# A change to a kernel

A Trainium2 kernel in raw Bass. Each change is traced through the code before it is run; then its result is given, and at the end why.

## The inputs

From the reference program:

~~~python
kernel_name = 'mk_sandwich_d1_jaxref_r8_4fcaf9'
~~~

The reference program's inputs, by name, type and shape:

~~~text
L0_attn_x: float32 [32, 256, 128]
L0_attn_in_proj_w: float32 [128, 512]
L0_attn_conv_w: float32 [256, 1, 3]
L0_attn_conv_b: float32 [256]
L0_attn_x_proj_w: float32 [256, 288]
L0_attn_dt_proj_w: float32 [256, 256]
L0_attn_dt_proj_b: float32 [256]
L0_attn_out_proj_w: float32 [256, 128]
L0_attn_A_log: float32 [256, 16]
L0_attn_D_param: float32 [256]
L0_ffn_gate_w: float32 [16, 128]
L0_ffn_Wg: float32 [16, 256, 128]
L0_ffn_Wu: float32 [16, 256, 128]
L0_ffn_Wd: float32 [16, 128, 256]
L0_ffn_Ws_g: float32 [256, 128]
L0_ffn_Ws_u: float32 [256, 128]
L0_ffn_Ws_d: float32 [128, 256]
~~~

## The kernel

This version passes the check below. Parts that the changes do not touch are left out, as marked.

~~~python
from contextlib import ExitStack
import numpy as np
import concourse.bass as bass
from concourse import mybir
F32 = mybir.dt.float32
BF16 = mybir.dt.bfloat16
ALU = mybir.AluOpType
ACT = mybir.ActivationFunctionType
AX = mybir.AxisListType
P = 128
EPS = 1e-5
LOG = "natural_log"
LOG_EXP = "natural_log_exp_and_others"
def build(nc, a, out):
    B, S, DM = a["x"].shape
    TOK = B * S
    TILES = TOK // P
    DI = a["w_z"].shape[1]
    H2 = DI // P
    NG = DI // 64
    NSP = 8
    PAIRS = B // 2
    N = 2 * S
    CH = N // P
    STEPS = H2 * 4
    ITEMS = 2 * STEPS
    SPI = 2
    x_v = a["x"].rearrange("b (c p) d -> p (b c) d", p=P)
    out_v = out.rearrange("b (c p) d -> p (b c) d", p=P)
    bc_rows = nc.dram_tensor("bc_rows", (2, 32, N), F32, kind="Internal").ap()
    with ExitStack() as top:
        def sb(name, shape, dt=F32, ctx=top):
            return ctx.enter_context(nc.sbuf_tensor(name, shape, dt))
        def sem(name, ctx=top):
            return ctx.enter_context(nc.semaphore(name))
        X = sb("X", [P, TILES, DM])
        ident = sb("ident", [P, P])
# ... lines 38 to 43 left out
        O = xhT[:, :, 0:S].rearrange("p b (c d) -> p b c d", d=DM)
        x_back = [sem(f"x_back{i}") for i in range(2)]
        mamba(nc, a, X, xhT, O, ident, stats, mv, lnv, rstd, eps, x_v, bc_rows, x_back,
              dict(B=B, S=S, DM=DM, TILES=TILES, DI=DI, H2=H2, NG=NG, NSP=NSP, PAIRS=PAIRS, N=N,
                   CH=CH, STEPS=STEPS, ITEMS=ITEMS, SPI=SPI))
        experts(nc, a, X, O, xhT, ident, eps, out_v, x_back, dict(B=B, S=S, DM=DM, TILES=TILES))
def mamba(nc, a, X, xhT, O, ident, stats, mv, lnv, rstd, eps, x_v, bc_rows, x_back, k):
    B, S, DM, TILES, DI, H2, NG = (k[n] for n in ("B", "S", "DM", "TILES", "DI", "H2", "NG"))
    NSP, PAIRS, N, CH, STEPS, ITEMS, SPI = (
        k[n] for n in ("NSP", "PAIRS", "N", "CH", "STEPS", "ITEMS", "SPI"))
# ... lines 54 to 56 left out
    with ExitStack() as ctx:
        def sb(name, shape, dt=F32):
            return ctx.enter_context(nc.sbuf_tensor(name, shape, dt))
# ... lines 60 to 67 left out
        w_out = sb("w_out", [P, 2, DM])
# ... lines 69 to 75 left out
        uz = sb("uz", [P, 2, 4, N])
        dd = sb("dd", [P, 2, H2, N])
        delta, absx = dd[:, 0], dd[:, 1]
        relux = sb("relux", [P, H2, N])
        logx = sb("logx", [P, H2, N])
        dup = sb("dup", [P, 2, 2, H2, 2, N])
        bcf = sb("bcf", [32, N])
        b_dup = sb("b_dup", [P, 2, NSP, N])
        c_dup = X[:].rearrange("p (k t) d -> p k (t d)", k=2).rearrange("p k (s n) -> p k s n", s=NSP)
        states = sb("states", [P, RING, SPI, N])
        da = ctx.enter_context(nc.psum_tensor("da", [P, 3, SPI, N], F32))
        yp = ctx.enter_context(nc.psum_tensor("yp", [P, N], F32))
        mp = ctx.enter_context(nc.psum_tensor("mp", [P, N], F32))
        xh = dup[:, 1, 0].rearrange("p h g (c d) -> p (h g) c d", d=DM)
# ... lines 90 to 94 left out
        tp = da[:, 0:2].rearrange("p k s n -> p (k s) n")
# ... lines 96 to 119 left out
        tp_ready = sem("tp_ready")
# ... lines 121 to 141 left out
        c_in = [[sem(f"c_in{i}{half}") for half in range(2)] for i in range(2)]
        dup_in = [[sem(f"dup_in{i}{h}") for h in range(H2)] for i in range(2)]
        block = ctx.enter_context(nc.Block())
        DELTA0, DELTA1, BC, OUT, Z0, Z1, CONV0, CONV1 = range(8)
        BEFORE = (CONV0, CONV1, DELTA0, DELTA1, BC, Z0, Z1)
        before = BEFORE.index
        def place(n, stage):
            if is_at(n, 0):
                return 9 + stage - (stage > OUT)
            if is_at(n, PAIRS - 1):
                return 8 * n + 6
            return 8 * n + 8 + stage
        def over_pairs(eng, body):
            body(0, 0, 0, True, False)
            with eng.Fori(0, (PAIRS - 4) // 2) as j:
                body(2 * j + 1, 1, j, False, False)
                body(2 * j + 2, 0, j + 1, False, False)
            for n in range(PAIRS - 3, PAIRS):
# ... lines 160 to 166 stand in the diff
        SOFT, SOFT_FIRST, BEFORE_SOFT, AFTER_SOFT = 1, 2, 4, 11
        def on_pool(i):
            return i in ON_POOL
        def pool_c(n, i):
            return POOL_C * n + sum(j <= i for j in ON_POOL)
        def dve_c(n, i):
            return DVE_C * n + i + 1 - sum(j <= i for j in ON_POOL)
        def user_before(i):
            j = i - 1
            while BUFFER[j % ITEMS] != BUFFER[i]:
                j -= 1
            return j
        def soft(m):
            return da[:, SOFT_FIRST if is_at(m, 0) else SOFT]
        def first_columns(v):
            return v.rearrange("p h (b t) -> p (h b) t", b=2)[:, :, 0:1]
# ... lines 183 to 185 left out
        def _(pe):
# ... lines 187 to 211 left out
            def output(m, par, no):
# ... lines 213 to 216 left out
                for c in range(CH):
                    for h in range(H2):
                        last = nc.tensor.matmul(mp[:, c * DM:(c + 1) * DM], uz[:, par, h, c * P:(c + 1) * P],
# ... lines 220 to 244 left out
            def turn(q):
                for n in range(QP * q, QP * q + QP):
                    pe.wait_ge(xh_ready, CH * (n + 1))
                    if n >= 4:
                        pe.wait_ge(tp_free, n - 3)
                    for c in range(CH):
                        last = nc.tensor.transpose(tp[:, n % 4, c * P:(c + 1) * P], xh[:, n % 4, c, :], ident[:])
                    last.then_inc(tp_ready, 1)
# ... lines 253 to 279 left out
            def body(n, par, uses, first, last):
                for s in range(STEPS):
# ... lines 282 to 284 left out
                    if s == OUT:
                        if not first:
# ... lines 287 to 294 left out
                    elif not first:
# ... lines 296 to 300 left out
        def _(act):
# ... lines 302 to 306 left out
            def decays(n, par, uses, first, last, i):
# ... lines 308 to 312 left out
                if not (first and j < 0):
# ... lines 314 to 319 left out
                if (first and j < 0) or i == AFTER_SOFT or not on_pool(j % ITEMS):
                    nc.scalar.activation(first_columns(factors), zeros[:], ACT.Copy)
                src = dup[:, par, 0, h, g, :].rearrange("p (b t) -> p b t", b=2)
                for s in range(SPI):
                    col = (2 * h + g) * NSP + s0 + s
                    ins = nc.scalar.activation(factors[:, s, :].rearrange("p (b t) -> p b t", b=2)[:, :, 1:S], src[:, :, 1:S],
                                               ACT.Exp, scale=decay[:, col:col + 1])
                ins.then_inc(da_ready, 1)
            def evacuate(stage, m, par, no):
# ... lines 329 to 332 left out
                elif stage in (Z0, Z1):
                    last = nc.scalar.activation(uz[:, par, stage - Z0, :], mp[:], ACT.Copy)
# ... lines 335 to 338 left out
                elif stage == OUT:
                    last = nc.scalar.activation(O[:, bass.ds(2 * m, 2)], mp[:].rearrange("p (b c d) -> p b c d", b=2, d=DM),
                                                ACT.Copy)
                last.then_inc(mp_free, 1)
            def negative_exp(m, no):
                act.wait_ge(mp_free, no + 1)
                nc.scalar.activation(absx, absx, ACT.Exp, scale=-1.0).then_inc(sp_exp, 1)
# ... lines 346 to 352 left out
            def softplus(m):
                act.wait_ge(sp_sum, m + 1)
                nc.scalar.activation(delta, soft(m), ACT.Copy, scale=-1.0).then_inc(delta_ready, 1)
            def parts(m, par, uses, no):
# ... lines 357 to 359 left out
                nc.scalar.activation(bcf[:], mp[0:32, :], ACT.Copy).then_inc(mp_free, 1)
            def inverse(part, t0, t1):
# ... lines 362 to 364 left out
                nc.scalar.activation(rstd[:, t0:t1], lnv[:, t0:t1], ACT.Exp, scale=-0.5).then_inc(rstd_ready, 1)
            def turned(q):
                for n in range(QP * q, QP * q + QP):
                    act.wait_ge(tp_ready, n + 1)
                    nc.scalar.activation(xhT[:, 2 * n:2 * n + 2, 1:S + 1], tp[:, n % 4, :].rearrange("p (b t) -> p b t", b=2),
                                         ACT.Copy).then_inc(tp_free, 1)
# ... lines 371 to 384 left out
            nc.scalar.activation(w_delta[:], wp[:, :, 0:DI], ACT.Copy).then_inc(wd_ready, 1)
# ... lines 386 to 402 left out
            def body(n, par, uses, first, last):
                nxt = uses + par if not isinstance(n, int) else (n + 1) // 2
                for s in range(STEPS):
                    for i in (2 * s, 2 * s + 1):
                        decays(n, par, uses, first, last, i)
# ... lines 408 to 410 left out
                    if s == 0:
# ... lines 412 to 414 left out
                        else:
                            evacuate(CONV1, n + 1, 1 - par, 8 if first else 8 * n + 7)
                            act.wait_ge(mp_free, 9 if first else 8 * n + 8)
                            nc.scalar.activation(uz[:, par, :, :], uz[:, par, :, :], ACT.Silu).then_inc(silu_done, 1)
                        nc.scalar.preload_act_table_set(LOG_EXP)
                    elif s == OUT + 1:
                        if not first:
# ... lines 422 to 441 left out
        def _(pool):
            def times_c(n, par, uses, i):
# ... lines 444 to 447 left out
                nc.gpsimd.tensor_tensor(states[:, i % RING], states[:, i % RING], c_dup[:, par, s0:s0 + SPI, :], ALU.mult
                                        ).then_inc(hc_pool, 1)
            nc.gpsimd.memset(ident[:], 0.0).then_inc(id_zero, 1)
            pool.wait_ge(id_zero, 1)
            nc.gpsimd.affine_select(out=ident[:], in_=ident[:], compare_op=ALU.not_equal, fill=1.0,
# ... lines 453 to 456 left out
            def body(n, par, uses, first, last):
                for i in range(ITEMS):
# ... lines 459 to 463 left out
                    if i % 2 == 0 and not (first and i < RING):
                        pool.wait_ge(sum_done, STEPS * n + (i - RING) // 2 + 1)
                    nc.gpsimd.tensor_tensor(states[:, i % RING], b_dup[:, par, s0:s0 + SPI, :],
                                            dup[:, par, 1, h, g, :].unsqueeze(1).broadcast_to([P, SPI, N]),
                                            ALU.mult).then_inc(dbu_ready, 1)
                    if on_pool((i - LAG) % ITEMS):
                        if i >= LAG:
                            times_c(n, par, uses, i - LAG)
                        elif not first:
                            times_c(n - 1, 1 - par, 0, i - LAG + ITEMS)
            over_pairs(pool, body)
            for i in ON_POOL:
# ... lines 476 to 478 left out
        def _(dve):
            def times_c(n, par, i):
                s0 = item(i)[1]
                dve.wait_ge(scan_done, ITEMS * n + i + 1)
                nc.vector.tensor_tensor(states[:, i % RING], da[:, BUFFER[i]], c_dup[:, par, s0:s0 + SPI, :], ALU.mult
# ... lines 484 to 487 left out
            def inputs(m, par):
                dve.wait_ge(delta_ready, m + 1)
                nc.vector.scalar_tensor_tensor(dd[:, 1], soft(m), -1.0, uz[:, 1 - par, 2:4, :], ALU.mult, ALU.mult
                                               ).then_inc(du_ready, 1)
            def gate(n, par, h):
# ... lines 493 to 495 left out
                nc.vector.tensor_tensor(uz[:, par, h, :], yp[:], uz[:, par, h, :], ALU.mult).then_inc(gate_done, 1)
# ... lines 497 to 502 left out
            def norm(q):
                for n in range(QP * q, QP * q + QP):
                    if n >= 4:
                        dve.wait_ge(tp_ready, n - 3)
                    for c in range(CH):
                        t = CH * n + c
                        nc.vector.tensor_scalar(xh[:, n % 4, c, :], X[:, t, :], mv[:, t, 0:1], rstd[:, t:t + 1],
                                                ALU.subtract, ALU.mult).then_inc(xh_ready, 1)
# ... lines 511 to 517 left out
            nc.vector.tensor_scalar(w_mean[:], w_mean[:], 1.0 / DM, None, ALU.mult).then_inc(centred, 1)
# ... lines 519 to 522 left out
            nc.vector.tensor_tensor(w_conv[:], conv_rows, w_u.unsqueeze(1).broadcast_to([P, 3, DI]), ALU.mult
                                    ).then_inc(wc_ready, 1)
            dve.wait_ge(id_ready, 1)
            for h in range(H2):
                nc.vector.tensor_scalar(skip_diag[:, h, :], ident[:], dskip[:, h:h + 1], None, ALU.mult).then_inc(skip_ready, 1)
            nc.vector.tensor_scalar(neg_ident[:], ident[:], -1.0, None, ALU.mult).then_inc(skip_ready, 1)
            nc.vector.tensor_tensor(fold[:], ident[:, 0:64], ident[:, 64:P], ALU.add).then_inc(skip_ready, 1)
            dve.wait_ge(rstd_ready, 1)
            norm(0)
            dve.wait_ge(exp_ready, 1)
            nc.vector.tensor_scalar(decay[:], decay[:], -1.0, None, ALU.mult).then_inc(decay_ready, 1)
# ... lines 534 to 537 left out
            norm(1)
            lost(0)
            inputs(0, 0)
            norm(2)
            norm(3)
            def body(n, par, uses, first, last):
                for i in range(ITEMS):
# ... lines 545 to 548 left out
                    nc.vector.tensor_tensor_scan(to.rearrange("p s t -> p (s t)"), factors.rearrange("p s t -> p (s t)"),
                                                 ring.rearrange("p s t -> p (s t)"),
                                                 0.0, ALU.mult, ALU.add).then_inc(scan_done, 1)
                    if i == 0 and not first:
# ... lines 553 to 557 left out
                    if i == 3 and not first:
# ... lines 559 to 570 left out
        def _(sp):
            def spread(m, par, uses):
                rows = bc_rows[par].rearrange("(k s) n -> k s n", k=4)
                def broadcast(dst, first, states, arrived):
                    count = states.stop - states.start
                    for sh in range(2):
                        sp.dma_start(dst[64 * sh:64 * sh + 64, states],
                                     rows[first + sh, states].unsqueeze(0).broadcast_to([64, count, N])
# ... lines 579 to 598 left out
                for half in range(2):
                    broadcast(c_dup[:, par], 0, slice(half * NSP // 2, (half + 1) * NSP // 2), c_in[par][half])
# ... lines 601 to 610 left out
            for i in range(2):
                sp.wait_ge(rows_out[i], 16 * PAIRS // 2)
                sp.wait_ge(b_in[i], 32 * PAIRS // 2)
                for half in range(2):
                    sp.wait_ge(c_in[i][half], 32 * PAIRS // 2)
            for i in range(2):
                half = slice(i * TILES // 2, (i + 1) * TILES // 2)
                sp.wait_ge(hc_dve, DVE_C * (PAIRS - 1 + i))
                sp.wait_ge(hc_pool, POOL_C * (PAIRS - 1 + i))
                sp.dma_start(X[:, half, :], x_v[:, half, :]).then_inc(x_back[i], 16)
def experts(nc, a, X, O, xhT, ident, eps, out_v, x_back, k):
    B, S, DM, TILES = (k[n] for n in ("B", "S", "DM", "TILES"))
    E, F = a["wgT"].shape[1:]
    CAP = int(S * 2.0 / E)
    FH = F // P
    PAIRS, N, CH = B // 2, 2 * S, 2 * S // P
    GB = P // E
    GROUPS = B // GB
    SLOTS = E * CAP
    EG = SLOTS // P
    Y = O
    with ExitStack() as ctx:
        def sb(name, shape, dt=F32, c=ctx):
            return c.enter_context(nc.sbuf_tensor(name, shape, dt))
# ... lines 635 to 638 left out
        mvf = sb("mvf", [P, TILES, 2])
        rstdf = sb("rstdf", [P, TILES])
        gate_wT = sb("gate_wT", [P, E])
        wsgT = sb("wsgT", [P, F])
        wsuT = sb("wsuT", [P, F])
        wsdT = sb("wsdT", [P, FH, DM])
        mask_e = sb("mask_e", [P, E])
        mask_b = sb("mask_b", [P, GB])
        pick_b = sb("pick_b", [P, GB, P], BF16)
        row_t = sb("row_t", [P, S])
        col_t = sb("col_t", [P, 2])
        idx_x = sb("idx_x", [P, GROUPS, SLOTS], BF16)
        slot_i = sb("slot_i", [P, EG, GROUPS, GB])
        slot_w = sb("slot_w", [P, EG, GROUPS, GB])
        def normed(dve, dst, t):
            return nc.vector.tensor_scalar(dst, X[:, bass.ds(t, 1), :], mvf[:, bass.ds(t, 1), 0], rstdf[:, bass.ds(t, 1)],
                                           ALU.subtract, ALU.mult)
# ... lines 656 to 661 stand in the diff
            lno = sb("lno", [P, 2, TILES], c=c)
# ... lines 663 to 669 stand in the diff
            gp, up = ps("gp", [P, FH, N], c), ps("up", [P, FH, N], c)
            top = sb("top", [P, TILES], c=c)
            den = sb("den", [P, TILES], c=c)
            scores = sb("scores", [P, 2, B, E], c=c)
            rest = sb("rest", [P, GROUPS, 2, S], c=c)
            L = sb("L", [P, TILES, E], c=c)
            best = sb("best", [P, GROUPS, CAP], c=c)
            best_i = sb("best_i", [P, GROUPS, CAP], mybir.dt.uint32, c=c)
            best_f = sb("best_f", [P, GROUPS, CAP], c=c)
            w_x = sb("w_x", [P, GROUPS, SLOTS], c=c)
            sp_t = [tp[:, g // 2, S * (g % 2):S * (g % 2) + S] for g in range(GROUPS)]
            sl = lp[:, 0:GROUPS * 2 * EG * GB].rearrange("p (g w e b) -> p g w e b", g=GROUPS, w=2, e=EG)
            me = mask_e[:].unsqueeze(2).broadcast_to([P, E, CAP])
            soft, exp_done, sc_ready, turned_s, found, taken, spread, expanded, w_expanded, sl_ready, sl_out = sems(
                c, "soft", "exp_done", "sc_ready", "turned_s", "found", "taken", "spread", "expanded", "w_expanded",
                "sl_ready", "sl_out")
            wf_loaded, ones_set, masks_ready, iota_ready, copied = sems(
                c, "wf_loaded", "ones_set", "masks_ready", "iota_ready", "copied")
            so_ready, mo_ready, lo_ready, ro_ready, on_ready, x0_ready = sems(
                c, "so_ready", "mo_ready", "lo_ready", "ro_ready", "on_ready", "x0_ready")
            sx_ready, mx_ready, lx_ready, rx_ready, x_ready = sems(c, "sx_ready", "mx_ready", "lx_ready", "rx_ready", "x_ready")
            comb_ready, xf_ready, tp_ready, hT_ready, lp_ready, lp_free = sems(
                c, "comb_ready", "xf_ready", "tp3_ready", "hT_ready", "lp_ready", "lp_free")
            gp_ready, gl_ready, up_ready, hs_ready, yp_ready, yp_free = sems(
                c, "gp_ready", "gl_ready", "up_ready", "hs_ready", "yp_ready", "yp_free")
            block = c.enter_context(nc.Block())
            EARLY = (PAIRS - 1) // 3
            def hT(n):
                return xhT[:, 2 * n:2 * n + 2, 0:S]
            @block.sync
            def _(sp):
                for tile, name in ((gate_wT, "gate_wT"), (wsgT, "wsgT"), (wsuT, "wsuT"), (wsdT, "wsdT")):
                    sp.dma_start(tile[:], a[name]).then_inc(wf_loaded, 16)
# ... lines 703 to 715 stand in the diff
                nc.gpsimd.memset(mask_b[:], 1.0).then_inc(ones_set, 1)
                nc.gpsimd.iota(i_t[:], pattern=[[1, S]], base=0, channel_multiplier=0).then_inc(iota_ready, 1)
                nc.gpsimd.iota(i_p[:], pattern=[[P, 2]], base=0, channel_multiplier=1).then_inc(iota_ready, 1)
                pool.wait_ge(ones_set, 2)
                nc.gpsimd.affine_select(out=mask_b[:], in_=mask_b[:], compare_op=ALU.is_ge, fill=0.0, base=0,
                                        pattern=[[-E, GB]], channel_multiplier=1).then_inc(masks_ready, 1)
                pool.wait_ge(masks_ready, 1)
                nc.gpsimd.affine_select(out=mask_b[:], in_=mask_b[:], compare_op=ALU.is_ge, fill=0.0, base=E - 1,
                                        pattern=[[E, GB]], channel_multiplier=-1).then_inc(masks_ready, 1)
                for n in range(GB):
                    if n:
                        pool.wait_ge(masks_ready, n + 2)
                    nc.gpsimd.affine_select(out=mask_e[:], in_=mask_e[:], compare_op=ALU.not_equal, fill=1.0,
                                            base=-E * n, pattern=[[-1, E]], channel_multiplier=1).then_inc(masks_ready, 1)
                for g in range(1, G4):
                    residual(g)
                for g in range(GROUPS):
                    pool.wait_ge(found, GROUPS * (CAP // 8 - 1) + g + 1)
                    nc.gpsimd.tensor_tensor(w_x[:, g].rearrange("p (e c) -> p e c", e=E), me,
                                            best[:, g].unsqueeze(1).broadcast_to([P, E, CAP]), ALU.mult).then_inc(w_expanded, 1)
            @block.scalar
            def _(act):
                def inverse(g, var, r, l, l_ready, r_ready):
                    gs = slice(g * GT, (g + 1) * GT)
                    nc.scalar.activation(lno[:, l, gs], var[:, gs], ACT.Ln, scale=1.0 / P, bias=eps[:, 0:1]).then_inc(l_ready, 1)
                    act.wait_ge(l_ready, g + 1)
                    nc.scalar.activation(r[:, gs], lno[:, l, gs], ACT.Exp, scale=-0.5).then_inc(r_ready, 1)
                def inverse_o(g):
                    act.wait_ge(mo_ready, g + 1)
                    inverse(g, var_o[:], rstdo, 0, lo_ready, ro_ready)
# ... lines 746 to 751 stand in the diff
                def gelu(m, h):
                    act.wait_ge(gp_ready, FH * m + h + 1)
                    if m:
                        act.wait_ge(hs_ready, FH * (m - 1) + h + 1)
                    nc.scalar.activation(gl[:, h], gp[:, h], ACT.Gelu).then_inc(gl_ready, 1)
                def evacuate(m):
                    act.wait_ge(yp_ready, m + 1)
                    nc.scalar.activation(Y[:, 2 * m:2 * m + 2], yp[:].rearrange("p (b c d) -> p b c d", b=2, d=DM),
                                         ACT.Copy).then_inc(yp_free, 1)
                nc.scalar.preload_act_table_set(LOG_EXP)
# ... lines 762 to 767 stand in the diff
                    if n % GP == 1 and g < G4 - 1:
                        nc.scalar.preload_act_table_set(LOG_EXP)
# ... lines 770 to 775 stand in the diff
                    if n > 3 and n % 3 == 1:
                        evacuate(n // 3 - 1)
                evacuate(EARLY - 1)
                for m in range(EARLY, PAIRS):
                    gelu(m, 0)
                    if m > EARLY:
                        evacuate(m - 1)
                    gelu(m, 1)
                    if m == EARLY:
                        act.wait_ge(soft, 2)
                        nc.scalar.activation(L[:], L[:], ACT.Exp).then_inc(exp_done, 1)
                evacuate(PAIRS - 1)
                act.wait_ge(yp_free, PAIRS)
            @block.vector
            def _(dve):
                combined = iter(range(1, 100))
                def deviations(g, source, s_ready):
# ... lines 793 to 797 left out
                def statistics_o(g):
                    gs, _, d_ap = deviations(g, lambda t: O[:, t // 2, t % 2, :], so_ready)
                    nc.vector.tensor_tensor(var_o[:, gs], st[:, gs, 2], st[:, gs, 5], ALU.add)
                    nc.vector.tensor_tensor(d_ap, st[:, gs, 1], st[:, gs, 4], ALU.subtract).then_inc(comb_ready, 1)
                    dve.wait_ge(comb_ready, next(combined))
                    nc.vector.scalar_tensor_tensor(d_ap, d_ap, P / 4, d_ap, ALU.mult, ALU.mult).then_inc(comb_ready, 1)
                    dve.wait_ge(comb_ready, next(combined))
                    nc.vector.tensor_tensor(var_o[:, gs], var_o[:, gs], d_ap, ALU.add).then_inc(mo_ready, 1)
                def statistics_x(g):
                    if g:
                        dve.wait_ge(x_ready, GP * g)
                    else:
                        dve.wait_ge(x0_ready, GT)
                    gs, s_ap, d_ap = deviations(g, lambda t: X[:, t, :], sx_ready)
                    nc.vector.tensor_tensor(s_ap, st[:, gs, 1], st[:, gs, 4], ALU.add)
                    nc.vector.tensor_tensor(mvf[:, gs, 1], st[:, gs, 2], st[:, gs, 5], ALU.add)
                    nc.vector.tensor_tensor(d_ap, st[:, gs, 1], st[:, gs, 4], ALU.subtract).then_inc(comb_ready, 1)
                    dve.wait_ge(comb_ready, next(combined))
                    nc.vector.tensor_scalar(mvf[:, gs, 0], s_ap, 0.5, None, ALU.mult).then_inc(mx_ready, 1)
                    nc.vector.scalar_tensor_tensor(d_ap, d_ap, P / 4, d_ap, ALU.mult, ALU.mult).then_inc(comb_ready, 1)
                    dve.wait_ge(comb_ready, next(combined))
# ... lines 819 to 832 stand in the diff
                        dve.wait_ge(yp_ready, m)
                    for h in range(FH):
                        dve.wait_ge(up_ready, FH * m + h + 1)
                        dve.wait_ge(gl_ready, FH * m + h + 1)
                        nc.vector.tensor_tensor(hs[:, h], gl[:, h], up[:, h], ALU.mult).then_inc(hs_ready, 1)
                def round_of(r, g):
                    src = sp_t[g] if r == 0 else rest[:, g, (r - 1) % 2, :]
                    if r == 0:
                        dve.wait_ge(turned_s, g - g % 2 + 2)
                    else:
                        dve.wait_ge(taken, GROUPS * (r - 1) + g + 1)
                    b8 = best[:, g, 8 * r:8 * r + 8]
                    nc.vector.max(b8, src).then_inc(found, 1)
                    dve.wait_ge(found, GROUPS * r + g + 1)
                    nc.vector.max_index(best_i[:, g, 8 * r:8 * r + 8], b8, src).then_inc(spread, 1)
                    if r < CAP // 8 - 1:
                        nc.vector.match_replace(rest[:, g, r % 2, :], b8, src, -1.0).then_inc(taken, 1)
                statistics_o(0)
                dve.wait_ge(iota_ready, 2)
                nc.vector.tensor_copy(row_t[:], i_t[:]).then_inc(copied, 1)
                nc.vector.tensor_copy(col_t[:], i_p[:]).then_inc(copied, 1)
                dve.wait_ge(ro_ready, 1)
                dve.wait_ge(x_back[0], 16)
                for t in range(GT):
# ... lines 857 to 880 stand in the diff
                nc.vector.tensor_tensor(L[:], L[:], top[:].unsqueeze(2).broadcast_to(wide), ALU.subtract).then_inc(soft, 1)
                products(EARLY)
                dve.wait_ge(exp_done, 1)
                nc.vector.tensor_reduce(den[:], L[:], AX.X, ALU.add).then_inc(soft, 1)
                dve.wait_ge(soft, 3)
                nc.vector.reciprocal(den[:], den[:]).then_inc(soft, 1)
                dve.wait_ge(soft, 4)
                lv = L[:].rearrange("p (b c) e -> p c b e", c=2)
                dv = den[:].rearrange("p (b c) -> p c b", c=2)
                for h in range(2):
                    nc.vector.tensor_tensor(scores[:, h], lv[:, h], dv[:, h].unsqueeze(2).broadcast_to([P, B, E]),
                                            ALU.mult).then_inc(sc_ready, 1)
                rounds = CAP // 8
                for r in range(rounds):
                    products(EARLY + 1 + r)
                    for g in range(GROUPS):
                        round_of(r, g)
                products(EARLY + 1 + rounds)
                n = rounds * GROUPS
                dve.wait_ge(spread, n)
                nc.vector.tensor_copy(best_f[:], best_i[:]).then_inc(spread, 1)
                dve.wait_ge(spread, n + 1)
                for g in range(GROUPS):
                    nc.vector.tensor_tensor(idx_x[:, g].rearrange("p (e c) -> p e c", e=E), me,
                                            best_f[:, g].unsqueeze(1).broadcast_to([P, E, CAP]), ALU.mult).then_inc(expanded, 1)
                for m in range(EARLY + 2 + rounds, PAIRS):
                    products(m)
                dve.wait_ge(sl_ready, 1)
                nc.vector.tensor_copy(slot_i[:], sl[:, :, 0].rearrange("p g e b -> p e g b")).then_inc(sl_out, 1)
                nc.vector.tensor_copy(slot_w[:], sl[:, :, 1].rearrange("p g e b -> p e g b")).then_inc(sl_out, 1)
                dve.wait_ge(sl_out, 2)
                dve.wait_ge(copied, 3)
            @block.tensor
            def _(pe):
                def turn(n):
                    pe.wait_ge(xf_ready, n + 1)
# ... lines 917 to 930 stand in the diff
                    if m:
                        pe.wait_ge(gl_ready, FH * (m - 1) + h + 1)
                        pe.wait_ge(hs_ready, FH * (m - 1) + h + 1)
                    gv, uv = (v[:, h].rearrange("p (b t) -> p b t", b=2) for v in (gp, up))
                    nc.tensor.matmul(gv, wsgT[:, h * P:(h + 1) * P], hT(m), start=True, stop=True).then_inc(gp_ready, 1)
                    nc.tensor.matmul(uv, wsuT[:, h * P:(h + 1) * P], hT(m), start=True, stop=True).then_inc(up_ready, 1)
                def down(m):
                    pe.wait_ge(hs_ready, FH * m + FH)
                    if m:
                        pe.wait_ge(yp_free, m)
                    for i in range(CH):
                        for h in range(FH):
                            mm = nc.tensor.matmul(yp[:, i * DM:(i + 1) * DM], hs[:, h, i * P:(i + 1) * P], wsdT[:, h, :],
                                                  start=(h == 0), stop=(h == FH - 1))
                    mm.then_inc(yp_ready, 1)
                def turn_scores():
                    pe.wait_ge(sc_ready, 2)
                    for g in range(GROUPS):
                        for h in range(2):
                            mm = nc.tensor.transpose(sp_t[g][:, h * P:(h + 1) * P],
                                                     scores[:, h, g * GB:(g + 1) * GB, :].rearrange("p b e -> p (b e)"), ident[:])
                        mm.then_inc(turned_s, 1)
                def slots():
                    for g in range(GROUPS):
                        for w, (x, mask, ready) in enumerate(((idx_x, pick_b[:, :, 0], expanded), (w_x, mask_b[:], w_expanded))):
                            pe.wait_ge(ready, g + 1)
                            for e in range(EG):
                                mm = nc.tensor.matmul(sl[:, g, w, e, :], x[:, g, e * P:(e + 1) * P], mask, start=True, stop=True)
                    mm.then_inc(sl_ready, 1)
# ... lines 960 to 980 left out
        XG = sb("XG", [P, E, B, CAP])
        WB = 2
        weights = [sb("wg", [P, WB, F]), sb("wu", [P, WB, F]), sb("wd", [P, WB, FH, DM])]
# ... lines 984 to 987 left out
        gather(nc, XG, normed, idx_x, pick_b, col_t, load_weights, k)
        XO = XG[:].rearrange("p (g e) b c -> p g (e b c)", g=EG).rearrange("p g (b d) -> p g b d", d=DM)
        first_out = sb("first_out", [P, 1, B, DM])
# ... lines 991 to 1001 left out
def gather(nc, XG, normed, idx_x, pick_b, col_t, load_weights, k):
    E, B, CAP = XG.shape[1:]
    SLOTS, GB, DM = E * CAP, pick_b.shape[1], k["DM"]
    with ExitStack() as c:
        def sb(name, shape, dt=F32):
            return c.enter_context(nc.sbuf_tensor(name, shape, dt))
        xt = sb("xt", [P, B, 2, DM])
        x_hi, x_lo = sb("x_hi", [P, B, 2, DM], BF16), sb("x_lo", [P, 2, 2, 2, DM], BF16)
# ... lines 1010 to 1012 left out
        xp = c.enter_context(nc.psum_tensor("xp", [P, 2, SLOTS], F32))
# ... lines 1014 to 1023 left out
        def _(pe):
# ... lines 1025 to 1029 left out
            def take(n, par):
# ... lines 1031 to 1034 left out
                for h in range(2):
                    parts = x_hi[:, bass.ds(n, 1), h, :], x_lo[:, par, 0, h, :], x_lo[:, par, 1, h, :]
                    for i, part in enumerate(parts):
                        mm = nc.tensor.matmul(xp[:, par], part, hot[:, par, h, :], start=(h + i == 0), stop=(h + i == 3))
                mm.then_inc(xp_ready, 1)
# ... lines 1040 to 1055 left out
        def _(act):
            def index_copy(n, par):
# ... lines 1058 to 1060 left out
                nc.scalar.activation(ib[:, par], ip[:, par], ACT.Copy).then_inc(ib_ready, 1)
            def high(n):
                act.wait_ge(xt_ready, 2 * n + 2)
                nc.scalar.activation(x_hi[:, bass.ds(n, 1)], xt[:, bass.ds(n, 1)], ACT.Copy).then_inc(hi_ready, 1)
            def middle(n, par):
# ... lines 1066 to 1068 left out
                nc.scalar.activation(x_lo[:, par:par + 1, 0], xt[:, bass.ds(n, 1)], ACT.Copy).then_inc(mid_ready, 1)
            def body(n, par):
# ... lines 1071 to 1076 left out
                nc.scalar.activation(XG[:, :, bass.ds(n, 1), :], xp[:, par].rearrange("p (e c) -> p e c", e=E), ACT.Copy
# ... lines 1078 to 1087 left out
        def _(dve):
            def norms(n):
                for h in range(2):
                    normed(dve, xt[:, bass.ds(n, 1), h, :], 2 * n + h).then_inc(xt_ready, 1)
# ... lines 1092 to 1124 left out
def run_experts(nc, XG, XO, first_out, weights, w_in, load_weights):
    E, B, CAP = XG.shape[1:]
# ... lines 1127 to 1130 left out
    DM = wd.shape[3]
    BT = P // CAP
    EP = P // CAP
    with ExitStack() as c:
        def sb(name, shape):
            return c.enter_context(nc.sbuf_tensor(name, shape, F32))
# ... lines 1137 to 1139 left out
        dp = c.enter_context(nc.psum_tensor("dpx", [P, 2, M], F32))
# ... lines 1141 to 1144 left out
        def _(sp):
            with sp.Fori(0, E // 2 - 1) as j:
# ... lines 1147 to 1151 left out
        def _(pe):
# ... lines 1153 to 1160 left out
            def down(n, par, chunk):
# ... lines 1162 to 1165 left out
                for q in range(M // P):
                    for h in range(FH):
                        mm = nc.tensor.matmul(dp[:, chunk, q * DM:(q + 1) * DM], hx[:, chunk, h, q * P:(q + 1) * P],
                                              wd[:, par, h, :], start=(h == 0), stop=(h == FH - 1))
                mm.then_inc(dp_ready, 1)
# ... lines 1171 to 1180 left out
            with pe.Fori(0, E // 2 - 1) as j:
                expert(2 * j + 1, 1, j + 1)
                expert(2 * j + 2, 0, j + 1)
            expert(E - 1, 1, 0, last=True)
        @block.scalar
        def _(act):
# ... lines 1187 to 1192 left out
            def put_away(n, e, chunk, dst):
                act.wait_ge(dp_ready, 2 * n + chunk + 1)
                for b in range(BT):
                    to = dst[CAP * e:CAP * e + CAP, :, CB * chunk:CB * chunk + CB, :].rearrange(
                        "p g (q b) d -> p (g q) b d", b=BT)[:, :, b, :]
                    ins = nc.scalar.activation(to, dp[CAP * b:CAP * b + CAP, chunk].rearrange("p (q d) -> p q d", d=DM), ACT.Copy)
                ins.then_inc(dp_free, 1)
            def group(g, dst):
                for e in range(EP):
# ... lines 1202 to 1204 left out
                    if not is_at(n, E - 1):
# ... lines 1206 to 1209 left out
            with act.Fori(1, E // EP - 1) as g:
                group(g, XO[:, bass.ds(g - 1, 1)])
            group(E // EP - 1, XO[:, E // EP - 2:E // EP - 1])
            act.wait_ge(dp_free, 2 * E)
        @block.vector
        def _(dve):
            def body(k, par):
                for h in range(FH):
# ... lines 1218 to 1221 left out
                    nc.vector.tensor_tensor(hx[:, par, h], gl[:, h], up[:, h], ALU.mult).then_inc(hx_ready, 1)
            by_two(dve, 2 * E, body)
            dve.wait_ge(hx_ready, FH * 2 * E)
def scatter(nc, X, Y, made, row_t, slot_i, slot_w, eps, out_v, k):
    S, DM, TILES = k["S"], k["DM"], k["TILES"]
    B, EG = k["B"], len(made)
    G4, GB = 4, B // 4
    PB = GB // 2
    AT = GB
    DE = EG // 2
    AE = EG - DE
    slot_ib, slot_wb = (v[:].rearrange("p e g b -> p e (g b)") for v in (slot_i, slot_w))
    with ExitStack() as c:
        def sb(name, shape):
            return c.enter_context(nc.sbuf_tensor(name, shape, F32))
# ... lines 1237 to 1241 left out
        yp = c.enter_context(nc.psum_tensor("yss", [P, 2, 512], F32))
# ... lines 1243 to 1248 left out
        def _(pe):
            def body(n, par):
# ... lines 1251 to 1254 left out
                for h in range(2):
                    for g in range(EG):
                        mm = nc.tensor.matmul(yp[:, par, h * DM:(h + 1) * DM], put[:, par, g, h * P:(h + 1) * P],
                                              made[g][:, bass.ds(n, 1), :], start=(g == 0), stop=(g == EG - 1))
                mm.then_inc(yp_ready, 1)
            by_two(pe, B, body, 3)
        @block.scalar
        def _(act):
            def places(n, par):
# ... lines 1264 to 1268 left out
                for e in range(AE):
                    act.wait_ge(dist_ready, AE * n + e + 1)
                    ins = nc.scalar.activation(put[:, par, DE + e], dist[:, par, e], ACT.Relu,
                                               scale=neg_w[:, e, bass.ds(n, 1)], bias=slot_wb[:, DE + e, bass.ds(n, 1)])
                ins.then_inc(put_act, 1)
            nc.scalar.preload_act_table_set(LOG)
            nc.scalar.activation(neg_i[:], slot_ib[:, DE:], ACT.Copy, scale=-1.0).then_inc(neg_ready, 1)
            nc.scalar.activation(neg_w[:], slot_wb[:, DE:], ACT.Copy, scale=-1.0).then_inc(neg_ready, 1)
# ... lines 1277 to 1279 left out
            nc.scalar.activation(lnv[:], part[:, 2, :], ACT.Ln, scale=1.0 / P, bias=eps[:, 0:1]).then_inc(ln_ready, 1)
            act.wait_ge(ln_ready, 1)
            nc.scalar.activation(rstd[:], lnv[:], ACT.Exp, scale=-0.5).then_inc(r_ready, 1)
            act.wait_ge(shift_ready, 1)
            for g in range(G4):
                for t in range(2 * GB * (g + 1) - AT, 2 * GB * (g + 1)):
                    yt = Y[:, t // 2, t % 2, :]
                    ins = nc.scalar.activation(yt, yt, ACT.Identity, scale=rstd[:, t:t + 1], bias=shift[:, t:t + 1])
                ins.then_inc(n_act, 1)
            act.wait_ge(n_act, G4)
        @block.vector
        def _(dve):
            def places(n, par):
                if not is_at(n, 0, 1):
                    dve.wait_ge(yp_ready, n - 1)
                for e in range(DE):
                    ins = nc.vector.tensor_scalar(put[:, par, e, :], row_t[:], slot_ib[:, e, bass.ds(n, 1)],
                                                  slot_wb[:, e, bass.ds(n, 1)], ALU.is_equal, ALU.mult)
                ins.then_inc(put_dve, 1)
            def body(n, par):
                dve.wait_ge(yp_ready, n + 1)
                yb = Y[:, bass.ds(n, 1)]
                nc.vector.tensor_tensor(yb, yp[:, par, 0:2 * DM].rearrange("p (c d) -> p c d", c=2), yb, ALU.add
# ... lines 1303 to 1317 left out
            nc.vector.scalar_tensor_tensor(diff, diff, P / 4, diff, ALU.mult, ALU.mult).then_inc(sq_ready, 1)
            dve.wait_ge(sq_ready, 4)
            nc.vector.tensor_tensor(var, var, diff, ALU.add).then_inc(var_ready, 1)
            nc.vector.tensor_scalar(mean[:], total, 0.5, None, ALU.mult).then_inc(sq_ready, 1)
            dve.wait_ge(sq_ready, 5)
            dve.wait_ge(r_ready, 1)
            nc.vector.scalar_tensor_tensor(shift[:], mean[:], -1.0, rstd[:], ALU.mult, ALU.mult).then_inc(shift_ready, 1)
            def norm(g):
                for t in range(2 * GB * g, 2 * GB * (g + 1) - AT):
                    yt = Y[:, t // 2, t % 2, :]
                    nc.vector.tensor_scalar(yt, yt, mean[:, t:t + 1], rstd[:, t:t + 1], ALU.subtract, ALU.mult
                                            ).then_inc(n_dve, 1)
# ... lines 1330 to 1334 left out
            norm(0)
            for g in range(1, G4):
                norm(g)
                add(g - 1)
            add(G4 - 1)
        @block.gpsimd
        def _(pool):
            with pool.Fori(0, G4) as g:
# ... lines 1343 to 1346 left out
        def _(sp):
            with sp.Fori(0, G4) as g:
# ... lines 1349 to 1352 left out
            sp.wait_ge(stored, 16 * G4)
# ... lines 1354 to 1367 left out
def lay_out(inputs):
    i = {n.removeprefix("L0_"): np.asarray(v) for n, v in inputs.items()}
    DI, E, F, D = i["attn_out_proj_w"].shape[0], *i["ffn_Wg"].shape
# ... lines 1371 to 1374 left out
    return {
# ... lines 1376 to 1387 left out
        "gate_wT": np.ascontiguousarray(i["ffn_gate_w"].T),
        "wgT": np.ascontiguousarray(i["ffn_Wg"].transpose(2, 0, 1)),
        "wuT": np.ascontiguousarray(i["ffn_Wu"].transpose(2, 0, 1)),
        "wdT": np.ascontiguousarray(i["ffn_Wd"].reshape(E, D, F // P, P).transpose(3, 0, 2, 1)),
# ... lines 1392 to 1395 left out
~~~

## The check

Each version is built for the chip and then run in the instruction-level simulator with its race detector on. The run must end, and the outputs must be finite and agree with the reference within bounds. A version can fail by a data race, a semaphore race, a deadlock, NaN or inf, wrong values, a read of memory that it has not written, or a refusal by the build. The simulator fills memory that was never written with NaN and refuses most reads of bytes that still belong to an earlier tile. The race detector takes semaphore waits and drains, with what follows from them, as order. Queue order serves between TensorE's matmuls and transposes, except in the row-tile case below; on another engine it does not order a compute instruction's write after an earlier compute instruction's read, whatever the distance. It also counts as data races, when nothing orders them, two engines on one PSUM bank and 32-partition quadrant, reads included; two matmuls from different row tiles of one tiling mode into one bank and quadrant; and two Pool instructions in which different Q7 cores both read or both write the same 16 partitions, the cores being counted from each operand's start partition. A wait on an engine's compute instruction covers its earlier compute instructions. Most reads of SBUF or PSUM bytes last written under another tensor's name are refused, padding included.

## Change 1, to the kernel above

~~~diff
--- before.py
+++ after.py
@@ -160,7 +160,7 @@
                 body(n, n % 2, n // 2, False, n == PAIRS - 1)
         def item(i):
             return i // 8, SPI * (i % 8 // 2), i % 2
-        ON_POOL = (1, 4, 7, 10, 13)
+        ON_POOL = (1, 4, 6, 7, 11, 14)
         POOL_C = len(ON_POOL)
         DVE_C = ITEMS - POOL_C
         BUFFER = (0, 1, 2, 0, 1, 2, 0, 2, 0, 2, 0, 1, 2, 0, 1, 2)
@@ -656,6 +656,8 @@
         with ExitStack() as c:
             G4 = 4
             GP, GT = PAIRS // G4, TILES // G4
+            XF = 4
+            LP = N // (CH * E)
             st = sb("st", [P, TILES, 6], c=c)
             var_o = sb("var_o", [P, TILES], c=c)
             part = sb("part", [P, 2, TILES], c=c)
@@ -663,7 +665,7 @@
             rstdo = sb("rstdo", [P, TILES], c=c)
             i_t = sb("i_t", [P, S], mybir.dt.int32, c=c)
             i_p = sb("i_p", [P, 2], mybir.dt.int32, c=c)
-            xf = sb("xf", [P, 2, CH, DM], c=c)
+            xf = sb("xf", [P, XF, CH, DM], c=c)
             gl = sb("gl", [P, FH, N], c=c)
             hs = sb("hs", [P, FH, N], c=c)
             tp, lp, yp = ps("tp3", [P, 2, N], c), ps("lp3", [P, N], c), ps("yp3", [P, N], c)
@@ -703,13 +705,9 @@
             @block.gpsimd
             def _(pool):
                 def residual(g):
-                    pool.wait_ge(ro_ready, g + 1)
                     pool.wait_ge(x_back[2 * g // G4], 16)
                     for n in range(GP * g, GP * g + GP):
-                        for t in range(CH * n, CH * n + CH):
-                            o = O[:, t // 2, t % 2, :]
-                            nc.gpsimd.tensor_scalar(o, o, rstdo[:, t:t + 1], None, ALU.mult).then_inc(on_ready, 1)
-                        pool.wait_ge(on_ready, CH * (n - GP) + CH)
+                        pool.wait_ge(on_ready, n - GP + 1)
                         gx = X[:, CH * n:CH * n + CH, :].rearrange("p (b c) d -> p b c d", c=2)
                         nc.gpsimd.tensor_tensor(gx, gx, O[:, 2 * n:2 * n + 2], ALU.add).then_inc(x_ready, 1)
                 nc.gpsimd.memset(mask_e[:], 0.0).then_inc(ones_set, 1)
@@ -746,6 +744,12 @@
                 def inverse_x(g):
                     act.wait_ge(mx_ready, 2 * g + 2)
                     inverse(g, mvf[:, :, 1], rstdf, 1, lx_ready, rx_ready)
+                def scaled(n):
+                    act.wait_ge(ro_ready, n // GP + 1)
+                    for t in range(CH * n, CH * n + CH):
+                        o = O[:, t // 2, t % 2, :]
+                        ins = nc.scalar.activation(o, o, ACT.Copy, scale=rstdo[:, t:t + 1])
+                    ins.then_inc(on_ready, 1)
                 def turned(n):
                     act.wait_ge(tp_ready, n + 1)
                     nc.scalar.activation(hT(n), tp[:, n % 2].rearrange("p (b t) -> p b t", b=2), ACT.Copy).then_inc(hT_ready, 1)
@@ -762,6 +766,8 @@
                 inverse_o(0)
                 inverse_x(0)
                 inverse_o(1)
+                for n in range(GP, 2 * GP):
+                    scaled(n)
                 for n in range(PAIRS):
                     g = n // GP
                     turned(n)
@@ -770,6 +776,10 @@
                         inverse_x(g + 1)
                         if g < G4 - 2:
                             inverse_o(g + 2)
+                    if g < G4 - 2 and n % GP > 1:
+                        first = GP * (g + 2) + 2 * (n % GP - 2)
+                        scaled(first)
+                        scaled(first + 1)
                     if n % 3 == 2:
                         for h in range(FH):
                             gelu(n // 3, h)
@@ -819,14 +829,14 @@
                     nc.vector.tensor_tensor(mvf[:, gs, 1], mvf[:, gs, 1], d_ap, ALU.add).then_inc(mx_ready, 1)
                 def norm(n):
                     dve.wait_ge(rx_ready, n // GP + 1)
-                    if n > 1:
-                        dve.wait_ge(tp_ready, n - 1)
+                    if n >= XF:
+                        dve.wait_ge(tp_ready, n - XF + 1)
                     for i in range(CH):
-                        ins = normed(dve, xf[:, n % 2, i, :], CH * n + i)
+                        ins = normed(dve, xf[:, n % XF, i, :], CH * n + i)
                     ins.then_inc(xf_ready, 1)
-                def take_logits(n):
-                    dve.wait_ge(lp_ready, n + 1)
-                    nc.vector.tensor_copy(L[:, CH * n:CH * n + CH, :], lp[:, 0:CH * E].rearrange("p (c e) -> p c e", e=E)
+                def take_logits(half):
+                    dve.wait_ge(lp_ready, LP * (half + 1))
+                    nc.vector.tensor_copy(L[:, CH * LP * half:CH * LP * (half + 1), :], lp[:].rearrange("p (c e) -> p c e", e=E)
                                           ).then_inc(lp_free, 1)
                 def products(m):
                     if m:
@@ -857,24 +867,29 @@
                     nc.vector.scalar_tensor_tensor(X[:, t, :], O[:, t // 2, t % 2, :], rstdo[:, t:t + 1], X[:, t, :],
                                                    ALU.mult, ALU.add).then_inc(x0_ready, 1)
                 statistics_x(0)
+                norm(0)
+                norm(1)
                 statistics_o(1)
-                for n in range(PAIRS):
+                norm(2)
+                norm(3)
+                statistics_o(2)
+                for n in range(GP, PAIRS):
                     g = n // GP
+                    if n % GP == 0:
+                        statistics_x(g)
                     norm(n)
-                    if n:
-                        take_logits(n - 1)
-                    if n > 3 and n % 3 == 1:
+                    if n % 3 == 1:
                         products(n // 3 - 1)
-                    if n % GP == 1 and g < G4 - 1:
-                        statistics_x(g + 1)
-                    if n in (0, 2):
-                        statistics_o(2 + n // 2)
-                    if n == 3:
+                    if n == LP + 1:
+                        take_logits(0)
+                    if n == GP + 1:
+                        statistics_o(3)
+                    if n == GP:
                         dve.wait_ge(masks_ready, 2 + GB)
                         nc.vector.tensor_copy(pick_b[:], mask_b[:].unsqueeze(2).broadcast_to([P, GB, P])).then_inc(copied, 1)
                 products(EARLY - 1)
-                take_logits(PAIRS - 1)
-                dve.wait_ge(lp_free, PAIRS)
+                take_logits(1)
+                dve.wait_ge(lp_free, 2)
                 wide = [P, TILES, E]
                 nc.vector.tensor_reduce(top[:], L[:], AX.X, ALU.max).then_inc(soft, 1)
                 dve.wait_ge(soft, 1)
@@ -917,14 +932,15 @@
                     if n > 1:
                         pe.wait_ge(hT_ready, n - 1)
                     for i in range(CH):
-                        mm = nc.tensor.transpose(tp[:, n % 2, i * P:(i + 1) * P], xf[:, n % 2, i, :], ident[:])
+                        mm = nc.tensor.transpose(tp[:, n % 2, i * P:(i + 1) * P], xf[:, n % XF, i, :], ident[:])
                     mm.then_inc(tp_ready, 1)
                 def logits(n):
                     pe.wait_ge(hT_ready, n + 1)
-                    if n:
-                        pe.wait_ge(lp_free, n)
+                    if n == LP:
+                        pe.wait_ge(lp_free, 1)
                     for i in range(CH):
-                        mm = nc.tensor.matmul(lp[:, i * E:(i + 1) * E], hT(n)[:, i // 2, i % 2 * P:(i % 2 + 1) * P], gate_wT[:],
+                        at = (n % LP * CH + i) * E
+                        mm = nc.tensor.matmul(lp[:, at:at + E], hT(n)[:, i // 2, i % 2 * P:(i % 2 + 1) * P], gate_wT[:],
                                               start=True, stop=True)
                     mm.then_inc(lp_ready, 1)
                 def gate_up(m, h):
~~~

### Trace

1. The hunks.
- H1: `ON_POOL` goes from 5 to 6 items; touches `POOL_C`, `DVE_C`, `hc_pool`, `hc_dve`, `da` slots.
- H2, H3: `XF = 4`, `LP`; `xf` gets 4 slots.
- H4: `residual` loses its scaling and `ro_ready` wait; new `on_ready` count.
- H5 to H7: `scaled(n)` on ScalarE writes `O` in place.
- H8: `norm` uses `n % XF`; `take_logits(half)` reads all of `lp`.
- H9: VectorE order changes; `lp_free` ends at 2.
- H10: `turn` reads `xf[:, n % XF]`; `logits` writes `lp` at `at`.

2. Sizes. `BUFFER` has 16 entries, so ITEMS=16, H2=2. `yp` is one `[P, N]` tile and `da` takes 6 more banks with `mp` the eighth, giving N=512, S=256, CH=4. `c_dup` views `X` as 2×8×512 per partition, so TILES×DM=8192; with DM=128, TILES=64, PAIRS=16, GP=4, GT=16, EARLY=5. `sp_t` fits 4 groups into `tp`; B=32 with GROUPS=4 gives GB=8, E=16, LP=512/64=8. `xf` grows by 4096 bytes per partition; the total cannot be formed.

3. H1, counts. POOL_C=6, DVE_C=10; `pool_c`, `dve_c` and the sync engine's last waits derive from these. The tail `for i in ON_POOL` handles items whose `i + LAG` passes ITEMS; its body and LAG are left out. Item 14 is the new latest pool item.

4. H1, who last read `da[:, BUFFER[i]]`? VectorE's `times_c` reads `da[:, BUFFER[i]]`; Pool's reads `states` and not `da`, so for pool items the scan evidently writes to `states`, and for VectorE items into `da`. `decays` re-zeroes `first_columns(factors)` when `not on_pool(j % ITEMS)`, computed from the tuple. Predecessors: 6→3, 7→5, 8→6, 9→7, 10→8, 11→4, 14→11, 1→14. With 4 and 11 still on Pool, `BEFORE_SOFT, AFTER_SOFT = 4, 11` keep slot 1 free between them; `i == AFTER_SOFT` forces the re-zero. Item 11 moves to Pool: its own placement does not alter who reads slot 1 before it. Item 14 now skips the re-zero: item 11 only reads its factors, whose first columns were zeroed at 11, so they stay zero. Item 1 after 14 likewise. The wait lines in `decays` and the scan are left out.

5. H1, Pool against TensorE on `states`. Pool waits `sum_done` per step before refilling a ring slot. Step 3 holds items 6 and 7, both on Pool now; Pool runs `times_c(i - LAG)` for them at i=6+LAG and 7+LAG. TensorE's waits on `hc_pool`/`hc_dve` and RING are left out, so a cycle cannot be shown; earlier pool items met the same LAG against RING per item, and the refill of slot `i % RING` at even i waits on step `(i-RING)//2`, needing its items' `times_c` done. For an odd pool item 7, that needs 7+LAG < 6+RING; for odd item 11, 11+LAG < 10+RING, the same inequality that items 1, 7, 13 imposed. No tighter bound arises.

6. H4 to H7, `on_ready` values. `scaled` calls in order: 4,5,6,7 before the loop; g=0: n=2 gives first=8 (8,9), n=3 gives 10,11; g=1: n=6 gives 12,13, n=7 gives 14,15. Pair n is increment n-3. `residual` waits `n - GP + 1` = n-3: 1 at n=4, 12 at n=15. The values match. Each increment sits on the last activation, which covers the earlier ones.

7. `scaled` inputs. It waits `ro_ready >= n//GP+1`: 2 after `inverse_o(1)`, 3 after `inverse_o(2)` at loop n=1, 4 after `inverse_o(3)` at n=5; all issued earlier on ScalarE. Is the write to `O` ordered after VectorE's statistics read of `O`? `ro_ready` follows `mo_ready >= g+1`, incremented at the end of `statistics_o(g)`. Group 0 of `O`, read by the `x0_ready` lines, is not scaled. The removed `ro_ready` wait on Pool is carried through `on_ready`. Later ScalarE writes to `Y = O` in `evacuate(m)` follow `yp_ready`, back through `xf_ready`, `rx_ready`, `x_ready` for that pair's group, so Pool's read comes first. Operand check: `ACT.Copy` with a `[P,1]` pointer scale is new; the Trainium skill (ScalarE activation tables) notes Copy gets special operand handling in the back end but takes scale pointers generally; bias is not given here.

8. Deadlock walk. VectorE: so0, x0, sx0, norm0, norm1, so1, norm2, norm3, so2. ScalarE: io0, ix0, io1, scaled 4..7, turned0, turned1, ix1 (needs `mx_ready` 4). norm0..3 need only `rx_ready` 1. VectorE n=4: `statistics_x(1)` waits `x_ready` 4, which needs scaled 4..7: met. ix1, io2 proceed. norm4 waits `tp_ready` 1: met. products(0) at n=4 needs `gl_ready`; gelu(0) comes at ScalarE n=2 after scaled 8,9 and turned2; turn2 needs norm2 and `hT_ready` 1. TensorE's order is left out; every norm now runs no later relative to products than before, except `take_logits`. n=5: so3. ScalarE n=5: ix2 needs sx2, which VectorE issues at n=8, after products(1) at n=7. products(1) waits `yp_ready` 1 and gelu(1), which ScalarE issues at n=5.

9. Order within ScalarE's n=5 trip: `turned(5)`, then `if n % GP == 1 and g < G4 - 1`: `inverse_x(g + 1)` = `inverse_x(2)` with `act.wait_ge(mx_ready, 6)`; only afterwards `if n % 3 == 2: gelu(1, h)`. VectorE at n=7: `n % 3 == 1`, `products(7//3 - 1)` = `products(1)`, with `dve.wait_ge(gl_ready, FH*1 + h + 1)`, needing gelu(1, 0). `mx_ready` increments come only in `statistics_x`, two each: 4 after g=1; 6 needs `statistics_x(2)` at `n % GP == 0`, n=8. So ScalarE waits for VectorE's n=8, and VectorE at n=7 waits for a gelu queued behind that wait. Before the change `statistics_x(2)` stood at n=5, ahead of products(1). Check for g=1: ix1 at ScalarE n=1 needs sx1 at VectorE n=4, issued before products(0); no cycle there. The `preload` line between is no wait. The cycle holds on every schedule.

10. `lp`. `at` runs 0..448+48, ending at 512; one bank. Each matmul has start and stop and nothing accumulates, so clearing bits leaves data. `logits(8)` waits `lp_free` 1 from `take_logits(0)` at VectorE n=9, which waits `lp_ready` 8; both halves are fully written before reading. `L` slices 0:32 and 32:64 cover TILES. This lies past the hang.

11. `xf`. norm(n) rewrites slot n%4 after `tp_ready >= n-3`, the transpose of n-4: n=4 waits 1, n=7 waits 4. Ordered.

12. Weighing. No race appears before VectorE reaches n=7; H1 shows no fault in the printed lines, and the Copy scale operand is a small build risk. The cycle of step 9 between `act.wait_ge(mx_ready, 6)` and `dve.wait_ge(gl_ready, ...)` in `products(1)` is certain given PAIRS=16, GP=4. The forecast is a deadlock.

Verdict before the run: it deadlocks (chance of passing: 4 in 100).

### Result

The version deadlocked.

~~~text
DeadlockException: Deadlock detected!
simulate(): machine quiescent with 34 timeline(s) still parked — deadlock:
  core 0 I-3096: parked on SemWait { wait: SyncWait { sync_type: semaphore, id: 176, ant_name: Some("on_ready"), wait_mode: sem_ge_imm, wait_value: Some(9), wait_reg: None }, receive_overhead_ns: 35 }
  core 0 I-3195: parked on SemWait { wait: SyncWait { sync_type: semaphore, id: 179, ant_name: Some("mx_ready"), wait_mode: sem_ge_imm, wait_value: Some(6), wait_reg: None }, receive_overhead_ns: 8 }
[cut]
~~~

## Trying a fix

Step 9 found this cycle: the `mx_ready` 6 wait is `inverse_x(2)` on ScalarE. `on_ready` 9 is Pool's wait for pair 12, behind it. VectorE's line is cut. The repair issues gelu(1, h) before that wait, keeping the new VectorE order.

~~~diff
--- before.py
+++ after.py
@@ -772,4 +772,7 @@
                     g = n // GP
                     turned(n)
+                    if n % 3 == 2:
+                        for h in range(FH):
+                            gelu(n // 3, h)
                     if n % GP == 1 and g < G4 - 1:
                         nc.scalar.preload_act_table_set(LOG_EXP)
@@ -781,7 +784,4 @@
                         scaled(first)
                         scaled(first + 1)
-                    if n % 3 == 2:
-                        for h in range(FH):
-                            gelu(n // 3, h)
                     if n > 3 and n % 3 == 1:
                         evacuate(n // 3 - 1)
~~~

At n=5 ScalarE issues gelu(1, 0) and gelu(1, 1) first, so `products(1)` finishes and VectorE reaches `statistics_x(2)`. `inverse_x(3)` at n=9 follows gelu(2, h) of n=8, which `products(2)` needs, so it closes no cycle. Counts and space stay. At n=2 the gelus now precede `scaled(8)` and need nothing from it. TensorE's loop is left out, and a race hidden behind the hang is the main risk; passing is likely. Chance of passing: 79 in 100.

The patched version passed the check.

The run confirms that issuing the gelus first ends the hang and that no second fault shows in the simulator; the patched version was not run on a chip. The patch cures the fault and keeps all of the change. It gives up some freedom: `inverse_x(2)` and `inverse_o(3)` now queue behind gelu(1, h), and `scaled(8)` and `scaled(9)` behind gelu(0, h). Only n=5 holds both blocks.

## Why change 1 failed

The rule comes from the code: an engine's queue must not hold a signal behind a wait whose producer stands, on the other engine, after a wait for that signal. ScalarE held the gelus of n=5 that way. In the passing kernel the same ScalarE order was safe because `statistics_x(g + 1)` stood at `n % GP == 1`, n=5, ahead of `products(1)`.

These waits cannot be met in any order, so a chip would hang too (not run); the Trainium skill, "Debugging Trainium Hangs", lists unsatisfiable waits as a cause.

The trace in hindsight. Step 9 decided it, with the right cause.

Step 8 is right about the norms in "every norm now runs no later relative to products than before, except `take_logits`": the printed `products` calls keep their places among the norms, but that sentence leaves out that `statistics_x(g)` moved from n=1, 5, 9 to n=4, 8, 12. Step 9 caught that move. Step 4 is false in "With 4 and 11 still on Pool": item 11 was not in the old `ON_POOL`, as a later sentence of the step says; this did not bear on the hang.

Step 2 assumed DM=128; the waits for 9 and 6 fit GP=4. Steps 4 and 5 rested on left-out waits, RING and LAG. The patched version keeps `ON_POOL`, the Copy with a pointer scale, `xf` and `lp`, which settles those doubts for the build and the simulator.

To carry over. When a change moves a producer such as `statistics_x` to a later loop trip on one engine, list every wait that now stands before it there, and check whether the engine that consumes it issues those signals only after its own wait on the moved producer. Run every group, since the cycle here closed at g=2 and not at g=1.
